# A change to a kernel

A Trainium2 kernel in raw Bass. Each change is traced through the code before it is run; then its result is given, and at the end why.

## The inputs

From the reference program:

~~~python
kernel_name = 'mk_seq_postln_d1_jaxref_r8_72d564'
_drawn_inputs = setup_inputs
def setup_inputs(seed: int=0):
    np.random.seed(seed)
    _w = jnp.asarray
    def _L0_attn_setup():
        import jax, jax.numpy as jnp
        import numpy as np
        EMBED_DIM = 256
        NUM_HEADS = 16
        HEAD_DIM = EMBED_DIM // NUM_HEADS
        BASE = 10000.0
        def rotate_half(x):
            half = x.shape[-1] // 2
            x1, x2 = (x[..., :half], x[..., half:])
            return jnp.concatenate([-x2, x1], axis=-1)
        def apply_rope(x, base=BASE):
            S, Dh = (x.shape[-2], x.shape[-1])
            inv_freq = 1.0 / base ** (jnp.arange(0, Dh, 2, dtype=jnp.float32) / Dh)
            t = jnp.arange(S, dtype=jnp.float32)
            freqs = jnp.einsum('i,j->ij', t, inv_freq)
            emb = jnp.concatenate([freqs, freqs], axis=-1)
            return x * jnp.cos(emb) + rotate_half(x) * jnp.sin(emb)
        key = jax.random.key(seed)
        ks = jax.random.split(key, 9)
        B, S, D = (2, 256, EMBED_DIM)
        xavier = lambda k, shape: jax.random.uniform(k, shape, jnp.float32, -1.0, 1.0) * float(np.sqrt(6.0 / (shape[0] + shape[1])))
        return {'x': jax.random.normal(ks[0], (B, S, D), jnp.float32), 'q_w': xavier(ks[1], (D, D)), 'k_w': xavier(ks[2], (D, D)), 'v_w': xavier(ks[3], (D, D)), 'q_b': jnp.zeros((D,), jnp.float32), 'k_b': jnp.zeros((D,), jnp.float32), 'v_b': jnp.zeros((D,), jnp.float32), 'out_w': xavier(ks[4], (D, D)), 'out_b': jnp.zeros((D,), jnp.float32)}
    _L0_attn_in = _L0_attn_setup()
    def _L0_ffn_setup():
        import jax, jax.numpy as jnp
        import numpy as np
        B, S, H, E, I, TOPK = (1, 128, 256, 16, 128, 2)
        SCALE = 1.0
        key = jax.random.key(seed)
        k0, k1, k2, k3 = jax.random.split(key, 4)
        hidden_states = jax.random.normal(k0, (B, S, H), dtype=jnp.float32)
        gate_w = jax.random.normal(k1, (E, H), dtype=jnp.float32) * 0.02
        gate_up_proj = jax.random.normal(k2, (E, H, 2 * I), dtype=jnp.float32) / np.sqrt(H)
        down_proj = jax.random.normal(k3, (E, I, H), dtype=jnp.float32) / np.sqrt(I)
        return {'hidden_states': hidden_states, 'gate_w': gate_w, 'gate_up_proj': gate_up_proj, 'down_proj': down_proj}
    _L0_ffn_in = _L0_ffn_setup()
    _d = {'L0_attn_x': _L0_attn_in['x'], 'L0_attn_q_w': _L0_attn_in['q_w'], 'L0_attn_k_w': _L0_attn_in['k_w'], 'L0_attn_v_w': _L0_attn_in['v_w'], 'L0_attn_q_b': _L0_attn_in['q_b'], 'L0_attn_k_b': _L0_attn_in['k_b'], 'L0_attn_v_b': _L0_attn_in['v_b'], 'L0_attn_out_w': _L0_attn_in['out_w'], 'L0_attn_out_b': _L0_attn_in['out_b'], 'L0_ffn_gate_w': _L0_ffn_in['gate_w'], 'L0_ffn_gate_up_proj': _L0_ffn_in['gate_up_proj'], 'L0_ffn_down_proj': _L0_ffn_in['down_proj']}
    _x0 = _d['L0_attn_x']
    _d['L0_attn_x'] = jax.random.normal(jax.random.fold_in(jax.random.key(seed), 1), (16, 256, 256), dtype=_x0.dtype)
    del _x0
    return _d
def setup_inputs(seed=0):
    import zlib
    import numpy as np
    out = dict(_drawn_inputs(seed))
    spreads = {'L0_attn_q_b': (0.0, 0.1),
     'L0_attn_k_b': (0.0, 0.1),
     'L0_attn_v_b': (0.0, 0.1),
     'L0_attn_out_b': (0.0, 0.1)}
    factors = {}
    for name, (base, spread) in spreads.items():
        noise = np.random.default_rng([zlib.crc32(name.encode()), seed]).standard_normal(out[name].shape)
        drawn = base * np.exp(spread * noise) if base else spread * noise
        out[name] = jnp.asarray(drawn.astype(out[name].dtype))
    for name, factor in factors.items():
        out[name] = (out[name] * factor).astype(out[name].dtype)
    return out
~~~

## The kernel

This version passes the check below. Parts that the changes do not touch are left out, as marked.

~~~python
from contextlib import ExitStack
import concourse.bass as bass
import numpy as np
from concourse import mybir
ALU = mybir.AluOpType
ACT = mybir.ActivationFunctionType
AX = mybir.AxisListType
F32 = mybir.dt.float32
BF16 = mybir.dt.bfloat16
F16 = mybir.dt.float16
I32 = mybir.dt.int32
P = 128
B, S, D = 16, 256, 256
H, DH = 16, 16
E, I, TOPK = 16, 128, 2
TOK = B * S
TILES = TOK // P
KC = D // P
ST = S // P
EPS = 1e-5
SCALE = float(DH) ** -0.5
NBLK = (TOK * TOPK + E * (P - 1)) // P
NBLK += NBLK % 2
# ... lines 24 to 29 stand in the diff
_at = 0
for _name, _n in (("ident", P), ("before", P), ("cos", ST * P), ("sin", ST * P), ("rev", E), ("full", TILES),
                  ("lower", E * E), ("iota", P), ("blocks", NBLK), ("token", TILES)):
    CONST[_name] = (_at, _at + _n)
    _at += _n
NCONST = _at
UNITS = [
    (0, "qk0", 0), (0, "pv0", 3), (0, "lg", 5), (0, "mt3", 3),
# ... lines 38 to 45 left out
NAMES = [u[1] for u in UNITS]
LAG = {u[1]: u[2] for u in UNITS}
BANK = {name: n % 2 for n, name in enumerate(NAMES)}
# ... lines 49 to 60 left out
def build(nc, x, xT, wqkT, wvT, woT, gateT, bqk, bv, bo, gup, down, const, out):
# ... lines 62 to 68 left out
    with ExitStack() as ctx:
        def sb(name, shape, dt=F32):
            return ctx.enter_context(nc.sbuf_tensor(name, shape, dt))
        def sem(name):
            return ctx.enter_context(nc.semaphore(name))
        cst = sb("cst", [P, NCONST])
        def c(name):
            a, b = CONST[name]
            return cst[:, a:b]
        ident16 = sb("ident16", [P, P], BF16)
        before16 = sb("before16", [P, P], BF16)
        ones16 = sb("ones16", [P, P], BF16)
        iota16 = sb("iota16", [P, P], F16)
        blocks16 = sb("blocks16", [P, NBLK], F16)
# ... lines 83 to 97 left out
        planes = sb("planes", [P, 2, ST, 3, 2 * D], BF16)
        planesT = sb("planesT", [P, 4, 3, S], BF16)
        stacks = sb("stacks", [P, 2, 2, 2, 8, S], BF16)
        V = sb("V", [P, 2, ST, H, 32])
# ... lines 102 to 107 left out
        attn = sb("attn", [P, ST, D])
        attnT = sb("attnT", [P, KC, S])
        y = sb("y", [P, ST, D])
# ... lines 111 to 113 left out
        rstd = sb("rstd", [P, ST])
        x1 = sb("x1", [P, 2, ST, D])
        x1T = sb("x1T", [P, KC, S])
        logits = sb("logits", [P, TILES, E])
        wgu = sb("wgu", [P, KC, E, 2 * I])
        late = stacks[:].rearrange("p a b c h t -> p (a b c h t)").bitcast(F32)
        wgu_flat = wgu[:].rearrange("p c e f -> p c (e f)")
# ... lines 121 to 133 stand in the diff
        w_top = sb("w_top", [P, 2, TILES])
        chosen16 = sb("chosen16", [P, TILES, E], BF16)
        counts = sb("counts", [P, 4, E])
        slot_f = sb("slot_f", [P, 2, TILES])
# ... lines 138 to 151 stand in the diff
        interT = sb("interT", [P, 2, P])
        yb = sb("yb", [P, 4, D])
        slot_cur = sb("slot_cur", [P, 2, TOPK, GT], I32)
        z = sb("z", [P, 2, GT, D])
        z_stats = sb("z_stats", [P, 2, GT, 6])
        z_moments = sb("z_moments", [P, 2, GT, 2])
        z_var = sb("z_var", [P, 2, GT])
        z_rs = sb("z_rs", [P, 2, GT])
        ps_score = ctx.enter_context(nc.psum_tensor("ps_score", [P, 2, 4, S], F32))
        ps_max = ctx.enter_context(nc.psum_tensor("ps_max", [P, 2, ST, S], F32))
        ps_unit = ctx.enter_context(nc.psum_tensor("ps_unit", [P, 2, 512], F32))
        s_const, s_wqk, s_w, s_experts = (sem("const_loaded"), sem("qk_weights_loaded"), sem("weights_loaded"),
                                          sem("experts_loaded"))
        s_setup, s_setup_pool = sem("setup_vector"), sem("setup_pool")
        s_xqk = [sem(f"xT_qk_loaded{u}") for u in range(2)]
        s_xv = [sem(f"xT_v_loaded{u}") for u in range(2)]
        s_xn = [sem(f"xn_loaded{u}") for u in range(2)]
        s_stack = [sem(f"stack_half_loaded{u}") for u in range(2)]
        s_mrows = [sem(f"max_rows_loaded{g}") for g in range(4)]
        s_x1_out = sem("x1_written")
        filled = {n: sem(f"filled_{n}") for n in NAMES}
        emptied = {n: sem(f"emptied_{n}") for n in NAMES}
        s_score, s_exp = sem("score_pair_filled"), sem("exp_pair_done")
        s_max, s_red = sem("max_head_filled"), sem("max_head_reduced")
        s_mhi, s_mpl = sem("max_high_plane"), sem("max_planes_done")
        s_rope = sem("rope_step")
        s_xb, s_inv = sem("x_with_bias"), sem("sums_inverted")
        s_stats, s_mom, s_ve, s_rstd, s_x1 = (sem("ln_stats"), sem("ln_moments"), sem("ln_var_eps"),
# ... lines 180 to 187 stand in the diff
        s_it, s_ite = sem("interT_filled"), sem("interT_emptied")
        s_y, s_ye = sem("block_y_filled"), sem("block_y_emptied")
        s_ys = [sem(f"block_y_written{u}") for u in range(4)]
        s_slc, s_yt = sem("slots_copied"), [[sem(f"y_gathered{u}_{n}") for n in range(GT)] for u in range(2)]
        s_x1b = [sem(f"x1_reloaded{u}") for u in range(2)]
        s_z, s_zs, s_zm, s_zv, s_zr, s_o = (sem("z_step"), sem("z_stats"), sem("z_moments"), sem("z_var_eps"),
                                            sem("z_rstd"), sem("out_done"))
        s_out = [sem(f"out_written{u}") for u in range(2)]
        def unit(name, dt=F32):
            bank = ps_unit[:, BANK[name], :]
            return bank if dt == F32 else bank.bitcast(dt)
        def wait_bank(pe, i, name):
            n = NAMES.index(name)
            for back in range(1, len(UNITS) * (MAXLAG + 2)):
# ... lines 202 to 204 left out
                if BANK[other] == BANK[name] and runs(turn, LAG[other]):
                    if isinstance(turn, int) and turn < 0:
                        return
                    pe.wait_ge(emptied[other], turn - LAG[other] + 1)
                    return
        def is_filled(engine, i, name):
            engine.wait_ge(filled[name], i - LAG[name] + 1)
        def was_emptied(engine, i, name):
# ... lines 213 to 218 stand in the diff
        X = AX.X
        block = ctx.enter_context(nc.Block())
        @block.sync
        def _(sp):
            sp.dma_start(xT_qk[:, 0], xT_c[:, :, 0:S]).then_inc(s_xqk[0], 16)
            sp.dma_start(wqk[:], wqkT.rearrange("(c p) n -> p c n", p=P)).then_inc(s_wqk, 16)
            sp.dma_start(bqk_sb[:], bqk).then_inc(s_wqk, 16)
            sp.dma_start(cst[:], const).then_inc(s_const, 16)
            for dst, src in ((wv[:], wvT.rearrange("(c p) n -> p c n", p=P)),
                             (wo[:], woT.rearrange("(c p) n -> p c n", p=P)),
                             (gw[:], gateT.rearrange("(c p) n -> p c n", p=P)), (bv_sb[:], bv), (bo_sb[:], bo)):
                sp.dma_start(dst, src).then_inc(s_w, 16)
            def stack_plane(b, u, hh, l):
                for j in range(3 - l):
                    at = STACK_AT[j] + l * DH
                    sp.dma_start(stacks[at:at + DH, u, 0, hh], planesT[:, hh, l, :]).then_inc(s_stack[hh], 16)
                for r in range(3 - l):
                    at = STACK_AT[l] + r * DH
                    sp.dma_start(stacks[at:at + DH, u, 1, hh], planesT[:, 2 + hh, l, :]).then_inc(s_stack[hh], 16)
            def body(i, u):
                if runs(i + 1, 0):
                    if not isinstance(i, int) or i >= 1:
                        sp.wait_ge(filled["qk1"], i)
                    sp.dma_start(xT_qk[:, 1 - u], xT_c[:, :, bass.ds((i + 1) * S, S)]).then_inc(s_xqk[1 - u], 16)
                if runs(i, 1):
                    if not isinstance(i, int) or i >= 3:
                        sp.wait_ge(filled["vv"], i - 2)
                    sp.dma_start(xT_v[:, 1 - u], xT_c[:, :, bass.ds((i - 1) * S, S)]).then_inc(s_xv[1 - u], 16)
                if runs(i, 3):
                    if not isinstance(i, int) or i >= 5:
                        sp.wait_ge(s_xb, i - 4)
                    sp.dma_start(xn[:, 1 - u], x_t[:, bass.ds((i - 3) * ST, ST), :]).then_inc(s_xn[1 - u], 16)
                if runs(i, 1):
                    for l in range(3):
                        was_emptied(sp, i, f"tp{l}")
                        if l == 0 and runs(i, 3):
                            sp.wait_ge(s_score, 8 * (i - 3) + 4)
                        stack_plane(i - 1, 1 - u, 0, l)
                    if runs(i, 3):
                        sp.wait_ge(s_score, 8 * (i - 3) + 8)
                    for l in range(3):
                        stack_plane(i - 1, 1 - u, 1, l)
                if runs(i, 4):
                    sp.wait_ge(s_x1, ST * (i - 4) + ST)
                    sp.dma_start(x1_t[:, bass.ds((i - 4) * ST, ST), :], x1[:, u]).then_inc(s_x1_out, 16)
                if isinstance(i, int) and i == 2:
                    for chunk in range(KC):
                        sp.dma_start(wgu[:, chunk], gup[:, chunk * P:(chunk + 1) * P, :].rearrange("e p f -> p e f")
                                     ).then_inc(s_experts, 16)
                if isinstance(i, int) and i == B + 2:
                    sp.wait_ge(s_score, 8 * B)
                    sp.dma_start(wdn, down.rearrange("e p h -> p e h")).then_inc(s_experts, 16)
            iterations(sp, body)
            with sp.Fori(0, NBLK // 4) as trip:
                for u in range(4):
                    b = 4 * trip + u
                    sp.wait_ge(s_ye, b + 1)
                    sp.dma_start(ys_t[:, bass.ds(b, 1), :], yb[:, u:u + 1, :]).then_inc(s_ys[u], 16)
            def reload(g, u):
                sp.dma_start(x1b[:, u], x1_t[:, bass.ds(GT * g, GT), :]).then_inc(s_x1b[u], 16)
# ... lines 279 to 285 stand in the diff
                for u in range(2):
                    g = 2 * trip + u
                    sp.wait_ge(s_z, 2 * GT * g + 2 * GT)
                    reload(g + 2, u)
                    store(g, u)
            store(GROUPS - 2, 0)
            for n in range(0, GT, 2):
                t = TILES - GT + n
                sp.wait_ge(s_o, t + 2)
                sp.dma_start(out_t[:, t:t + 2, :], o[:, 1, n:n + 2]).then_inc(s_out[1], 16)
            sp.wait_ge(s_out[0], 16 * GROUPS // 2)
            sp.wait_ge(s_out[1], 16 * (GROUPS // 2 - 1 + GT // 2))
        @block.gpsimd
        def _(pool):
# ... lines 300 to 305 left out
            def rope(i, u, t):
# ... lines 307 to 315 left out
                pool.wait_ge(emptied[f"qk{t}"], i + 1)
                pool.tensor_tensor(a4, q4, cos, ALU.mult).then_inc(s_rope, 1)
                for lo, other in ((0, h), (h, 0)):
                    pool.tensor_tensor(b4[:, :, lo:lo + h], q4[:, :, other:other + h],
                                       sin[:, lo:lo + h].unsqueeze(1).to_broadcast([P, 4, h]),
                                       ALU.mult).then_inc(s_rope, 1)
                pool.wait_ge(s_rope, n + 3)
                pool.tensor_tensor(rope_a[:], rope_a[:], rope_b[:], ALU.add).then_inc(s_rope, 1)
# ... lines 324 to 327 left out
                pool.tensor_scalar(planes[:, u, t, 0], rope_a[:], 1.0, 0.0, ALU.mult, ALU.add).then_inc(s_rope, 1)
                pool.wait_ge(s_rope, n + 5)
                pool.tensor_tensor(rope_b[:], rope_a[:], planes[:, u, t, 0], ALU.subtract).then_inc(s_rope, 1)
                pool.wait_ge(s_rope, n + 6)
                apart(pool)
                pool.tensor_scalar(planes[:, u, t, 1], rope_b[:], 1.0, 0.0, ALU.mult, ALU.add).then_inc(s_rope, 1)
                pool.wait_ge(s_rope, n + 7)
                pool.tensor_tensor(planes[:, u, t, 2], rope_b[:], planes[:, u, t, 1], ALU.subtract).then_inc(s_rope, 1)
            def body(i, u):
                if runs(i, 4):
                    b = i - 4
                    pool.wait_ge(s_xn[u], 8 * (b - u) + 16)
                    if not isinstance(i, int) or i >= 5:
                        pool.wait_ge(emptied["op"], b)
                    pool.tensor_tensor(xb[:], xn[:, u], bo_sb[:].unsqueeze(1).to_broadcast([P, ST, D]),
                                       ALU.add).then_inc(s_xb, 1)
                if runs(i, 0):
                    rope(i, u, 0)
                if runs(i, 4):
                    pool.wait_ge(s_mom, ST * b + ST)
                    apart(pool)
                    pool.tensor_scalar(vareps[:], moments[:, :, 1], 1.0, EPS, ALU.mult, ALU.add).then_inc(s_ve, 1)
                    pool.wait_ge(s_ve, b + 1)
                    pool.tensor_tensor(rstd[:], vareps[:], half_neg[:, 0:ST], ALU.pow).then_inc(s_rstd, 1)
# ... lines 352 to 358 stand in the diff
                    pool.wait_ge(s_idc, group + 1)
                if not first:
                    pool.wait_ge(s_xt, b - 7)
                apart(pool)
                pool.indirect_dma_start(out=xg[:, u, :], out_offset=None, in_=x1_dram,
                                        in_offset=bass.IndirectOffsetOnAxis(ap=id_cur[:, u:u + 1], axis=0)
# ... lines 365 to 367 left out
            with pool.Fori(0, NBLK // 8 - 1) as trip:
                for u in range(8):
                    gather(8 * trip + (8 + u), u, 2 * trip + (2 + u // 4), False)
            for u in range(4):
                pool.wait_ge(s_ys[u], 16 * NBLK // 4)
            def top(g, u, first):
                pool.wait_ge(s_slc, g + 1)
                for n in range(GT):
                    if not first:
                        pool.wait_ge(s_z, 2 * GT * (g - 2) + 4 * (n // 2) + 4)
# ... lines 378 to 382 left out
            def z_rstd(g, u):
                pool.wait_ge(s_zm, GT * g + GT)
                apart(pool)
                pool.tensor_scalar(z_var[:, u], z_moments[:, u, :, 1], 1.0, EPS, ALU.mult, ALU.add).then_inc(s_zv, 1)
# ... lines 387 to 398 left out
        def _(act):
            def empty(i, name, dst, src):
                is_filled(act, i, name)
                nc.scalar.copy(dst, src).then_inc(emptied[name], 1)
            def exp(b, pair, first):
                slot = pair % 4
                act.wait_ge(s_score, 8 * b + pair + 1)
                if pair >= 4:
                    act.wait_ge(filled[f"pv{(pair - 4) // 2}"], b + 1)
                elif not first:
# ... lines 409 to 414 stand in the diff
                        exp(i - lag, pair, isinstance(i, int) and i == lag)
                    for s, name, ulag in UNITS:
                        if s != step or not runs(i, ulag):
                            continue
                        if name[:2] == "pv":
                            g = int(name[2])
                            if not isinstance(i, int) or i >= 5:
                                act.wait_ge(filled["tr1"], i - 4)
                            empty(i, name, outT[:, 1 - u, g, :], unit(name)[:, 0:S])
                        elif name[:2] == "mt":
# ... lines 425 to 429 left out
                        elif name[:2] == "tp":
                            l = int(name[2])
                            if not isinstance(i, int) or i >= 2:
                                for half in s_stack:
                                    act.wait_ge(half, 16 * STACK_DMAS * (i - 1))
                            empty(i, name, planesT[:, :, l, :], unit(name, BF16).rearrange("p (c t) -> p c t", c=4))
                        elif name == "at":
# ... lines 437 to 446 stand in the diff
                act.wait_ge(s_xt, b + 1)
                if not isinstance(b, int) or b >= 2:
                    act.wait_ge(s_gu, b - 1)
                nc.scalar.copy(xgT[:, u].rearrange("p c t -> p (c t)"), ps_score[:, 0, 2 * u, :]).then_inc(s_xte, 1)
            def silu(b, u):
                act.wait_ge(s_gu, b + 1)
                if not isinstance(b, int) or b >= 2:
                    act.wait_ge(s_in, b - 1)
                nc.scalar.activation(sg[:, u, :], ps_score[:, 1, 2 * u, 0:P], ACT.Silu).then_inc(s_sg, 1)
            def blk(k, u8, trip8):
                full = not isinstance(k, int)
                if u8 % 4 == 0 and (full or k + 4 < NBLK) and (full or k > 0):
                    ids_copy(2 * trip8 + (u8 // 4 + 1), (u8 // 4 + 1) % 2)
                if full or k < NBLK:
                    xT_out(k, u8 % 2)
                if full or 0 <= k - 1 < NBLK:
# ... lines 463 to 467 left out
            with act.Fori(0, NBLK // 8 - 2) as trip:
                for u8 in range(8):
                    blk(8 * trip + (8 + u8), u8, trip + 1)
            for k in range(NBLK - 8, NBLK + 1):
                blk(k, k % 8, k // 8)
            def slots_copy(g, u, first):
# ... lines 474 to 479 stand in the diff
                for u in range(2):
                    slots_copy(2 * trip + (2 + u), u, False)
        @block.vector
        def _(dve):
            V_ = nc.vector
            V_.memset(ones16[:], 1.0).then_inc(s_setup, 1)
            pair = float(np.array([0x3F803F80], np.uint32).view(np.float32)[0])
# ... lines 487 to 490 left out
            V_.tensor_copy(before16[:], c("before")).then_inc(s_setup, 1)
            V_.tensor_copy(iota16[:], c("iota")).then_inc(s_setup, 1)
            V_.tensor_copy(blocks16[:], c("blocks")).then_inc(s_setup, 1)
# ... lines 494 to 496 left out
            def reduce_head(b, h):
                dve.wait_ge(s_max, 16 * b + h + 1)
                V_.tensor_reduce(negmax[:, :, h], ps_max[:, h % 2], X, ALU.max, negate=True).then_inc(s_red, 1)
# ... lines 500 to 505 left out
            def unit_out(i, u, name):
# ... lines 507 to 517 left out
                elif name[:2] == "tr":
# ... lines 519 to 522 left out
                    V_.tensor_tensor(attn[:, t].rearrange("p (h d) -> p h d", h=H), r[:, :, 0:DH],
                                     inv[:, t, :].unsqueeze(2).to_broadcast([P, H, DH]), ALU.mult).then_inc(emptied[name], 1)
                elif name == "op":
                    dve.wait_ge(s_xb, b + 1)
                    V_.tensor_tensor(y[:], unit(name).rearrange("p (t d) -> p t d", t=ST), xb[:],
                                     ALU.add).then_inc(emptied[name], 1)
# ... lines 529 to 535 left out
                elif name == "lg":
                    V_.tensor_copy(logits[:, bass.ds(b * ST, ST), :],
                                   unit(name)[:, 0:ST * E].rearrange("p (t e) -> p t e", t=ST)).then_inc(emptied[name], 1)
            def normalise(b, u, first):
# ... lines 540 to 543 left out
                for t in range(ST):
                    V_.tensor_scalar(x1[:, u, t, :], y[:, t, :], moments[:, t, 0:1], rstd[:, t:t + 1],
                                     ALU.subtract, ALU.mult).then_inc(s_x1, 1)
            def body(i, u):
                for step in range(8):
                    units = [name for s, name, lag in UNITS if s == step and runs(i, lag)]
                    for n in range(max(2, len(units))):
                        if n < 2 and runs(i, 2):
                            reduce_head(i - 2, 2 * step + n)
                            if n == 1 and step % 2:
                                max_planes(i - 2, step // 2)
                        if n < len(units) and units[n][:2] in ("qk", "vv", "tr", "op", "lg"):
# ... lines 556 to 630 stand in the diff
                    dve.wait_ge(s_it, b - 1)
                V_.tensor_tensor(inter[:, u, :], ps_score[:, 1, 2 * u, I:2 * I], sg[:, u, :], ALU.mult).then_inc(s_in, 1)
            def interT_out(b, u):
                dve.wait_ge(s_it, b + 1)
                if not isinstance(b, int) or b >= 2:
                    dve.wait_ge(s_y, b - 1)
                V_.tensor_copy(interT[:, u, :], ps_max[:, u, 0, 0:P]).then_inc(s_ite, 1)
            def y_out(b, u, u4):
                dve.wait_ge(s_y, b + 1)
                if not isinstance(b, int) or b >= 4:
                    dve.wait_ge(s_ys[u4], 4 * (b - u4))
                V_.tensor_copy(yb[:, u4, :], ps_unit[:, u, 0:D]).then_inc(s_ye, 1)
            def blk(k, u4):
                full = not isinstance(k, int)
# ... lines 645 to 700 left out
        def _(pe):
            T = nc.tensor
            ident = c("ident")
            def scores(b, pair, par, first):
# ... lines 705 to 708 left out
                for n in range(2):
                    head = 2 * pair + n
                    for kt in range(ST):
                        mm = T.matmul(ps_score[:, pair % 2, 2 * n + kt, :],
# ... lines 713 to 715 left out
            def max_scores(b, head, par, first):
# ... lines 717 to 720 left out
                for qt in range(ST):
                    mm = T.matmul(ps_max[:, head % 2, qt, :],
# ... lines 723 to 725 left out
            def fill(i, u, name):
                b, par = i - LAG[name], (u + LAG[name]) % 2
                wait_bank(pe, i, name)
                if name[:2] == "qk":
                    t = int(name[2])
                    pe.wait_ge(s_xqk[par], 8 * (b - par) + 16)
                    for k in range(KC):
                        mm = T.matmul(unit(name), xT_qk[:, par, k, t * P:(t + 1) * P], wqk[:, k, :],
                                      start=(k == 0), stop=(k == KC - 1))
                elif name == "vv":
                    pe.wait_ge(s_xv[par], 8 * (b - par) + 16)
                    for t in range(ST):
                        for k in range(KC):
                            mm = T.matmul(unit(name)[:, t * D:(t + 1) * D], xT_v[:, par, k, t * P:(t + 1) * P],
                                          wv[:, k, :], start=(k == 0), stop=(k == KC - 1))
                elif name[:2] == "tp":
# ... lines 742 to 744 left out
                    for t in range(ST):
                        for q in range(4):
                            mm = T.transpose(out4[:, q, t * P:(t + 1) * P], planes[:, par, t, l, q * P:(q + 1) * P],
                                             ident16[:])
                elif name[:2] == "mt":
                    g = int(name[2])
                    pe.wait_ge(s_mpl, 4 * b + g + 1)
                    for qt in range(ST):
                        mm = T.transpose(unit(name, BF16)[0:8, qt * P:(qt + 1) * P],
                                         mplanes[:, g, qt].rearrange("p l h -> p (l h)"), ident16[:])
                elif name[:2] == "pv":
# ... lines 756 to 758 left out
                    for kt in range(ST):
                        for n in range(4):
                            pair = 2 * g + n // 2
                            mm = T.matmul(unit(name)[32 * n:32 * n + 32, 0:S], V[:, par, kt, 4 * g + n, :],
                                          probs[:, pair % 4, 2 * (n % 2) + kt, :], start=(kt == 0), stop=(kt == ST - 1))
                elif name[:2] == "tr":
                    t = int(name[2])
                    was_emptied(pe, b + LAG["pv3"], "pv3")
                    for g in range(4):
                        mm = T.transpose(unit(name)[:, g * P:(g + 1) * P], outT[:, par, g, t * P:(t + 1) * P], ident)
                elif name in ("at", "xt"):
# ... lines 770 to 774 left out
                    for k in range(KC):
                        for t in range(ST):
                            mm = T.transpose(unit(name)[:, k * S + t * P:k * S + (t + 1) * P],
                                             src[:, t, k * P:(k + 1) * P], ident)
                elif name in ("op", "lg"):
                    before, lhs, w, n = ("at", attnT, wo, D) if name == "op" else ("xt", x1T, gw, E)
                    was_emptied(pe, b + LAG[before], before)
                    for t in range(ST):
                        for k in range(KC):
# ... lines 784 to 789 stand in the diff
                    pe.wait_ge(s_const, 16)
                    pe.wait_ge(s_setup, 6)
                    pe.wait_ge(s_setup_pool, 3)
                for step in range(8):
                    units = [name for s, name, lag in UNITS if s == step and runs(i, lag)]
                    lag, pair = (3, step + 2) if step < 6 else (2, step - 6)
                    if runs(i, lag):
                        scores(i - lag, pair, (u + lag) % 2, isinstance(i, int) and i == lag == 2)
                    for n in range(max(2, len(units))):
                        if n < 2 and runs(i, 2):
# ... lines 800 to 822 stand in the diff
                return pe.value_load(be_i[0:1, bass.ds(b, 1)], min_val=0, max_val=(E - 1) * D)
            def blk(k, u8):
                full = not isinstance(k, int)
                if full or 0 <= k - 3 < NBLK:
                    w_down = loaded[u8 - 3] if u8 >= 2 and (full or k < NBLK) else expert(k - 3)
                if full or 0 <= k - 1 < NBLK:
                    w_up = loaded[u8 - 1] = expert(k - 1)
                if full or k < NBLK:
# ... lines 831 to 834 left out
                    for n in range(KC):
                        mm = T.transpose(ps_score[:, 0, 2 * u, n * P:(n + 1) * P], xg[:, u8, n * P:(n + 1) * P], ident)
                    mm.then_inc(s_xt, 1)
                if full or 0 <= k - 1 < NBLK:
# ... lines 839 to 842 left out
                    for n in range(KC):
                        mm = T.matmul(ps_score[:, 1, 2 * u, :], xgT[:, u, n, :],
                                      wgu_flat[:, n, bass.ds(w_up, 2 * I)],
                                      start=(n == 0), stop=(n == KC - 1))
                    mm.then_inc(s_gu, 1)
                if full or 0 <= k - 2 < NBLK:
# ... lines 849 to 852 left out
                    T.transpose(ps_max[:, u, 0, 0:P], inter[:, u, :], ident).then_inc(s_it, 1)
# ... lines 854 to 868 left out
def constants():
    a = np.zeros((P, NCONST), np.float32)
    def put(name, v):
        lo, hi = CONST[name]
# ... lines 873 to 924 left out
~~~

## The check

Each version is built for the chip and then run in the instruction-level simulator with its race detector on. The run must end, and the outputs must be finite and agree with the reference within bounds. A version can fail by a data race, a semaphore race, a deadlock, NaN or inf, wrong values, a read of memory that it has not written, or a refusal by the build. The simulator fills memory that was never written with NaN and refuses most reads of bytes that still belong to an earlier tile.

## Change 1, to the kernel above

~~~diff
--- before.py
+++ after.py
@@ -24,6 +24,7 @@
 ID0 = TOK // 2
 GT = 4
 GROUPS = TILES // GT
+EARLY = 2 * (B - 2)
 QROWS = 6 * DH
 SROWS = QROWS + 2
 CONST = {}
@@ -121,13 +122,12 @@
         wdn_flat = late[:, 0:E * D]
         wdn = wdn_flat.rearrange("p (e h) -> p e h", e=E)
         y_top = late[:, E * D:2 * E * D].rearrange("p (u a k h) -> p u a k h", u=2, a=GT, k=TOPK)
+        planes_f = planes[:].rearrange("p u t l n -> p (u t l n)").bitcast(F32)
+        R = TILES * E
+        r_p, r_a, r_b, r_oh0, r_oh1, r_c = (planes_f[:, n * R:(n + 1) * R].rearrange("p (t e) -> p t e", e=E)
+                                            for n in range(6))
+        r_oh = (r_oh0, r_oh1)
         probs_f = probs[:].rearrange("p a b s -> p (a b s)")
-        R = TILES * E
-        r_p = probs_f[:, 0:R].rearrange("p (t e) -> p t e", e=E)
-        r_a = probs_f[:, R:2 * R].rearrange("p (t e) -> p t e", e=E)
-        r_b = probs_f[:, 2 * R:3 * R].rearrange("p (t e) -> p t e", e=E)
-        r_oh = [probs_f[:, (3 + k) * R:(4 + k) * R].rearrange("p (t e) -> p t e", e=E) for k in range(2)]
-        r_big = probs_f[:, 5 * R:5 * R + NBLK * E]
         x1b = probs_f[:, 0:2 * GT * D].rearrange("p (u a h) -> p u a h", u=2, a=GT)
         o = probs_f[:, 2 * GT * D:4 * GT * D].rearrange("p (u a h) -> p u a h", u=2, a=GT)
         col = sb("col", [P, 8, TILES])
@@ -138,14 +138,15 @@
         slot_i = sb("slot_i", [P, 2, TILES], I32)
         part_i = sb("part_i", [P, 2, 2, TILES], I32)
         part_f = sb("part_f", [P, 2, 2, TILES])
-        oh_in = sb("oh_in", [P, 4, P], F16)
-        oh_blk = sb("oh_blk", [P, 4, NBLK], F16)
+        base_f = sb("base_f", [P, 2, TILES])
+        oh_in = late[:, E * D:2 * E * D].bitcast(F16).rearrange("p (t k n) -> p t k n", t=TILES, k=TOPK)
+        oh_blk = sb("oh_blk", [P, TOPK, 8, NBLK], F16)
         ids_f = sb("ids_f", [P, NBLK])
         ids_i = sb("ids_i", [P, NBLK], I32)
         be_f = sb("be_f", [1, NBLK])
         be_i = sb("be_i", [1, NBLK], I32)
         id_cur = sb("id_cur", [P, 8], I32)
-        xg = planes[:].rearrange("p u t l n -> p (u t l n)").bitcast(F32)[:, 0:8 * D].rearrange("p (a h) -> p a h", a=8)
+        xg = probs_f[:, 2 * GT * D:2 * GT * D + 8 * D].rearrange("p (a h) -> p a h", a=8)
         xgT = sb("xgT", [P, 2, KC, P])
         sg = sb("sg", [P, 2, I])
         inter = sb("inter", [P, 2, I])
@@ -180,8 +181,10 @@
                                              sem("ln_rstd"), sem("x1_done"))
         s_rexp, s_r = sem("router_exp"), sem("router_step")
         s_pos = sem("positions_filled")
-        s_oh, s_ohu = sem("one_hots_done"), sem("one_hots_used")
-        s_route = sem("routing_done")
+        s_chosen, s_place = sem("experts_chosen"), sem("places_known")
+        s_ohin, s_blocks = sem("place_one_hots_done"), sem("blocks_known")
+        s_oh, s_ohu = [sem(f"block_one_hots_done{k}") for k in range(TOPK)], sem("one_hots_used")
+        s_ids, s_be, s_slots = sem("ids_ready"), sem("block_experts_ready"), sem("slots_ready")
         s_idc, s_xg = sem("block_ids_copied"), [sem(f"rows_gathered{u}") for u in range(8)]
         s_xt, s_xte = sem("block_xT_filled"), sem("block_xT_emptied")
         s_gu, s_sg, s_in = sem("gate_up_filled"), sem("gate_silu_done"), sem("inter_done")
@@ -213,6 +216,12 @@
             engine.wait_ge(emptied[name], i - LAG[name] + 1)
         def apart(engine):
             engine.nop(nofuse=True)
+        def block_one_hot(engine, ops, t, k):
+            if t >= 8:
+                engine.wait_ge(s_ohu, TOPK * (t - 8) + k + 1)
+            apart(engine)
+            ops.tensor_scalar(oh_blk[:, k, t % 8], blocks16[:], part_f[:, 0, k, t:t + 1],
+                              c("token")[:, t:t + 1], ALU.is_equal, ALU.mult).then_inc(s_oh[k], 1)
         N_W_DMA = 5
         STACK_DMAS = 12
         STACK_AT = (0, 3 * DH, 5 * DH)
@@ -279,7 +288,7 @@
             def store(g, u):
                 sp.wait_ge(s_o, GT * g + GT)
                 sp.dma_start(out_t[:, bass.ds(GT * g, GT), :], o[:, u]).then_inc(s_out[u], 16)
-            sp.wait_ge(s_route, 3)
+            sp.wait_ge(s_be, 1)
             for g in range(2):
                 reload(g, g)
             with sp.Fori(0, GROUPS // 2 - 1) as trip:
@@ -352,7 +361,17 @@
                 if runs(i, 0):
                     rope(i, u, 1)
             iterations(pool, body)
-            pool.wait_ge(s_route, 3)
+            pool.wait_ge(s_score, 8 * B)
+            for part, (lo, hi) in enumerate(((0, EARLY), (EARLY, TILES))):
+                pool.wait_ge(s_place, part + 1)
+                for t in range(lo, hi):
+                    for k in range(TOPK):
+                        apart(pool)
+                        pool.tensor_scalar(oh_in[:, t, k], iota16[:], part_f[:, 1, k, t:t + 1], None,
+                                           ALU.is_equal).then_inc(s_ohin, 1)
+            pool.wait_ge(s_blocks, 1)
+            for t in range(TILES):
+                block_one_hot(pool, pool, t, 1)
             pool.wait_ge(s_x1_out, 16 * B)
             def gather(b, u, group, first):
                 if u % 4 == 0:
@@ -409,6 +428,8 @@
                     act.wait_ge(filled[f"pv{(pair + 4) // 2}"], b)
                 nc.scalar.activation(probs[:, slot], ps_score[:, pair % 2], ACT.Exp, scale=SCALE).then_inc(s_exp, 1)
             def body(i, u):
+                if isinstance(i, int) and i == B + 2:
+                    router_exp(0, EARLY)
                 for step in range(8):
                     lag, pair = (3, step + 2) if step < 6 else (2, step - 6)
                     if runs(i, lag):
@@ -437,10 +458,12 @@
                             empty(i, name, attnT[:], unit(name).rearrange("p (c t) -> p c t", c=KC))
                         elif name == "xt":
                             empty(i, name, x1T[:], unit(name).rearrange("p (c t) -> p c t", c=KC))
+            def router_exp(lo, hi):
+                act.wait_ge(emptied["lg"], hi // ST)
+                nc.scalar.activation(r_p[:, lo:hi], logits[:, lo:hi], ACT.Exp, scale=-1.0).then_inc(s_rexp, 1)
             iterations(act, body)
-            act.wait_ge(emptied["lg"], B)
-            nc.scalar.activation(r_p, logits[:], ACT.Exp, scale=-1.0).then_inc(s_rexp, 1)
-            act.wait_ge(s_route, 3)
+            router_exp(EARLY, TILES)
+            act.wait_ge(s_ids, 1)
             def ids_copy(g, h):
                 nc.scalar.copy(id_cur[:, 4 * h:4 * h + 4], ids_i[:, bass.ds(4 * g, 4)]).then_inc(s_idc, 1)
             def xT_out(b, u):
@@ -474,6 +497,7 @@
                 if not first:
                     act.wait_ge(s_z, 2 * GT * (g - 1))
                 nc.scalar.copy(slot_cur[:, u], slot_i[:, :, bass.ds(GT * g, GT)]).then_inc(s_slc, 1)
+            act.wait_ge(s_slots, 1)
             slots_copy(0, 0, True)
             slots_copy(1, 1, True)
             with act.Fori(0, GROUPS // 2 - 1) as trip:
@@ -556,75 +580,108 @@
                             unit_out(i, u, units[n])
                     if step == 5 and runs(i, 4):
                         normalise(i - 4, u, isinstance(i, int) and i < 6)
+                    if isinstance(i, int):
+                        early_routing(i, step)
+            step_no = [0]
+            def done(ins):
+                step_no[0] += 1
+                ins.then_inc(s_r, 1)
+                dve.wait_ge(s_r, step_no[0])
+            def row(n, lo, hi):
+                return col[:, n, lo:hi]
+            def over_e(a, n):
+                return a.unsqueeze(2).to_broadcast([P, n, E])
+            def router_probs(lo, hi):
+                dve.wait_ge(s_rexp, 1 if lo == 0 else 2)
+                done(V_.tensor_scalar(r_a[:, lo:hi], r_p[:, lo:hi], 1.0, None, ALU.add))
+                done(V_.reciprocal(r_b[:, lo:hi], r_a[:, lo:hi]))
+                done(V_.reduce_sum(row(0, lo, hi), r_b[:, lo:hi], X))
+                done(V_.reciprocal(row(1, lo, hi), row(0, lo, hi)))
+                done(V_.tensor_tensor(r_p[:, lo:hi], r_b[:, lo:hi], over_e(row(1, lo, hi), hi - lo), ALU.mult))
+            def choose(lo, hi, k):
+                rev = c("rev").unsqueeze(1).to_broadcast([P, hi - lo, E])
+                done(V_.tensor_reduce(row(2 + k, lo, hi), r_p[:, lo:hi], X, ALU.max))
+                done(V_.tensor_tensor(r_a[:, lo:hi], r_p[:, lo:hi], over_e(row(2 + k, lo, hi), hi - lo), ALU.is_equal))
+                done(V_.tensor_tensor(r_b[:, lo:hi], r_a[:, lo:hi], rev, ALU.mult))
+                done(V_.tensor_reduce(row(4, lo, hi), r_b[:, lo:hi], X, ALU.max))
+                done(V_.tensor_tensor(r_oh[k][:, lo:hi], rev, over_e(row(4, lo, hi), hi - lo), ALU.is_equal))
+                if k == 0:
+                    done(V_.scalar_tensor_tensor(out=r_p[:, lo:hi], in0=r_oh[0][:, lo:hi], scalar=-4.0,
+                                                 in1=r_p[:, lo:hi], op0=ALU.mult, op1=ALU.add))
+                else:
+                    V_.tensor_tensor(chosen16[:, lo:hi], r_oh[0][:, lo:hi], r_oh[1][:, lo:hi], ALU.add).then_inc(s_chosen, 1)
+            def places(lo, hi):
+                n = hi - lo
+                dve.wait_ge(s_pos, 1 if lo == 0 else 3)
+                pos = ps_max[:, 0].rearrange("p t s -> p (t s)").rearrange("p (t e) -> p t e", e=E)[:, lo:hi]
+                V_.tensor_tensor(r_a[:, lo:hi], pos, r_oh[0][:, lo:hi], ALU.mult).then_inc(s_r, 1)
+                V_.tensor_tensor(r_b[:, lo:hi], pos, r_oh[1][:, lo:hi], ALU.mult).then_inc(s_r, 1)
+                step_no[0] += 2
+                dve.wait_ge(s_r, step_no[0])
+                V_.reduce_sum(slot_f[:, 0, lo:hi], r_a[:, lo:hi], X).then_inc(s_r, 1)
+                V_.reduce_sum(slot_f[:, 1, lo:hi], r_b[:, lo:hi], X).then_inc(s_r, 1)
+                step_no[0] += 2
+                dve.wait_ge(s_r, step_no[0])
+                done(V_.tensor_copy(slot_i[:, :, lo:hi], slot_f[:, :, lo:hi]))
+                V_.tensor_scalar(part_i[:, 0, :, lo:hi], slot_i[:, :, lo:hi], 7, None, ALU.arith_shift_right).then_inc(s_r, 1)
+                V_.tensor_scalar(part_i[:, 1, :, lo:hi], slot_i[:, :, lo:hi], P - 1, None, ALU.bitwise_and).then_inc(s_r, 1)
+                step_no[0] += 2
+                dve.wait_ge(s_r, step_no[0])
+                V_.tensor_copy(part_f[:, 1, :, lo:hi], part_i[:, 1, :, lo:hi]).then_inc(s_place, 1)
+                done(V_.tensor_copy(part_f[:, 0, :, lo:hi], part_i[:, 0, :, lo:hi]))
+            def early_routing(i, step):
+                if (i, step) == (B + 2, 1):
+                    router_probs(0, EARLY)
+                elif (i, step) == (B + 2, 3):
+                    choose(0, EARLY, 0)
+                elif (i, step) == (B + 2, 5):
+                    choose(0, EARLY, 1)
+                elif (i, step) == (B + 3, 5):
+                    places(0, EARLY)
             iterations(dve, body)
-            step = [0]
-            def done(ins):
-                step[0] += 1
-                ins.then_inc(s_r, 1)
-                dve.wait_ge(s_r, step[0])
-            def row(n):
-                return col[:, n, :]
-            def over_e(a):
-                return a.unsqueeze(2).to_broadcast([P, TILES, E])
-            rev = c("rev").unsqueeze(1).to_broadcast([P, TILES, E])
-            dve.wait_ge(s_rexp, 1)
-            done(V_.tensor_scalar(r_a, r_p, 1.0, None, ALU.add))
-            done(V_.reciprocal(r_b, r_a))
-            done(V_.reduce_sum(row(0), r_b, X))
-            done(V_.reciprocal(row(1), row(0)))
-            done(V_.tensor_tensor(r_p, r_b, over_e(row(1)), ALU.mult))
-            for k in range(TOPK):
-                done(V_.tensor_reduce(row(2 + k), r_p, X, ALU.max))
-                done(V_.tensor_tensor(r_a, r_p, over_e(row(2 + k)), ALU.is_equal))
-                done(V_.tensor_tensor(r_b, r_a, rev, ALU.mult))
-                done(V_.tensor_reduce(row(4), r_b, X, ALU.max))
-                done(V_.tensor_tensor(r_oh[k], rev, over_e(row(4)), ALU.is_equal))
-                if k == 0:
-                    done(V_.scalar_tensor_tensor(out=r_p, in0=r_oh[0], scalar=-4.0, in1=r_p, op0=ALU.mult, op1=ALU.add))
-            V_.tensor_tensor(chosen16[:], r_oh[0], r_oh[1], ALU.add).then_inc(s_route, 1)
-            done(V_.tensor_tensor(row(5), row(2), row(3), ALU.add))
-            done(V_.reciprocal(row(6), row(5)))
-            for k in range(TOPK):
-                done(V_.tensor_tensor(w_top[:, k, :], row(2 + k), row(6), ALU.mult))
+            router_probs(EARLY, TILES)
+            choose(EARLY, TILES, 0)
+            choose(EARLY, TILES, 1)
             dve.wait_ge(s_pos, 2)
-            cmp = r_big[:, 0:E * TILES].rearrange("p (e j) -> p e j", e=E)
+            cmp = r_c.rearrange("p t e -> p (t e)").rearrange("p (e j) -> p e j", e=E)
             done(V_.tensor_copy(counts[:, 3, :], ps_max[:, 1, 0, 0:E]))
             done(V_.tensor_tensor(cmp, counts[:, 3, :].unsqueeze(2).to_broadcast([P, E, TILES]),
                                   c("full").unsqueeze(1).to_broadcast([P, E, TILES]), ALU.is_gt))
+            places(EARLY, TILES)
             done(V_.reduce_sum(counts[:, 0, :], cmp, X))
-            low = r_big[:, 0:E * E].rearrange("p (e f) -> p e f", e=E)
+            low = r_c[:, 0:E]
             done(V_.tensor_tensor(low, counts[:, 0, :].unsqueeze(1).to_broadcast([P, E, E]),
                                   c("lower").rearrange("p (e f) -> p e f", e=E), ALU.mult))
             done(V_.reduce_sum(counts[:, 1, :], low, X))
+            before = counts[:, 1, :].unsqueeze(1).to_broadcast([P, TILES, E])
+            V_.tensor_tensor(r_a, before, r_oh[0], ALU.mult).then_inc(s_r, 1)
+            V_.tensor_tensor(r_b, before, r_oh[1], ALU.mult).then_inc(s_r, 1)
+            step_no[0] += 2
+            dve.wait_ge(s_r, step_no[0])
+            V_.reduce_sum(base_f[:, 0, :], r_a, X).then_inc(s_r, 1)
+            V_.reduce_sum(base_f[:, 1, :], r_b, X).then_inc(s_r, 1)
+            step_no[0] += 2
+            dve.wait_ge(s_r, step_no[0])
+            V_.tensor_tensor(part_f[:, 0], part_f[:, 0], base_f[:], ALU.add).then_inc(s_blocks, 1)
+            dve.wait_ge(s_blocks, 1)
+            for t in range(TILES):
+                block_one_hot(dve, V_, t, 0)
             done(V_.tensor_tensor(counts[:, 2, :], counts[:, 0, :], counts[:, 1, :], ALU.add))
-            done(V_.scalar_tensor_tensor(out=r_a, in0=counts[:, 1, :].unsqueeze(1).to_broadcast([P, TILES, E]),
-                                         scalar=float(P), in1=ps_max[:, 0].rearrange("p t s -> p (t s)").rearrange("p (t e) -> p t e", e=E),
-                                         op0=ALU.mult, op1=ALU.add))
-            for k in range(TOPK):
-                done(V_.tensor_tensor(r_b, r_a, r_oh[k], ALU.mult))
-                done(V_.reduce_sum(slot_f[:, k, :], r_b, X))
-            done(V_.tensor_copy(slot_i[:], slot_f[:]))
-            done(V_.tensor_scalar(part_i[:, 0], slot_i[:], 7, None, ALU.arith_shift_right))
-            done(V_.tensor_scalar(part_i[:, 1], slot_i[:], P - 1, None, ALU.bitwise_and))
-            done(V_.tensor_copy(part_f[:], part_i[:]))
-            ends = r_big[0:1, 0:NBLK * E].rearrange("p (b e) -> p b e", e=E)
+            dve.wait_ge(s_ohu, TILES * TOPK)
+            done(V_.tensor_scalar(ids_f[:], ps_unit[:, 0, 0:NBLK], float(ID0), None, ALU.add))
+            V_.tensor_copy(ids_i[:], ids_f[:]).then_inc(s_ids, 1)
+            ends = probs_f[0:1, 0:NBLK * E].rearrange("p (b e) -> p b e", e=E)
             done(V_.tensor_tensor(ends, c("blocks")[0:1].unsqueeze(2).to_broadcast([1, NBLK, E]),
                                   counts[0:1, 2, :].unsqueeze(1).to_broadcast([1, NBLK, E]), ALU.is_ge))
             done(V_.reduce_sum(be_f[:], ends, X))
-            V_.tensor_scalar(be_i[:], be_f[:], float(E - 1), float(D), ALU.min, ALU.mult).then_inc(s_route, 1)
-            n = 0
-            for t in range(TILES):
-                for k in range(TOPK):
-                    if n >= 4:
-                        dve.wait_ge(s_ohu, n - 3)
-                    V_.tensor_scalar(oh_in[:, n % 4], iota16[:], part_f[:, 1, k, t:t + 1], None,
-                                     ALU.is_equal).then_inc(s_oh, 1)
-                    V_.tensor_scalar(oh_blk[:, n % 4], blocks16[:], part_f[:, 0, k, t:t + 1],
-                                     c("token")[:, t:t + 1], ALU.is_equal, ALU.mult).then_inc(s_oh, 1)
-                    n += 1
-            dve.wait_ge(s_ohu, TILES * TOPK)
-            done(V_.tensor_scalar(ids_f[:], ps_unit[:, 0, 0:NBLK], float(ID0), None, ALU.add))
-            V_.tensor_copy(ids_i[:], ids_f[:]).then_inc(s_route, 1)
+            V_.tensor_scalar(be_i[:], be_f[:], float(E - 1), float(D), ALU.min, ALU.mult).then_inc(s_be, 1)
+            done(V_.scalar_tensor_tensor(out=slot_f[:], in0=base_f[:], scalar=float(P), in1=slot_f[:],
+                                         op0=ALU.mult, op1=ALU.add))
+            V_.tensor_copy(slot_i[:], slot_f[:]).then_inc(s_slots, 1)
+            done(V_.tensor_tensor(col[:, 5], col[:, 2], col[:, 3], ALU.add))
+            done(V_.reciprocal(col[:, 6], col[:, 5]))
+            for k in range(TOPK):
+                done(V_.tensor_tensor(w_top[:, k, :], col[:, 2 + k], col[:, 6], ALU.mult))
             def gated(b, u):
                 dve.wait_ge(s_sg, b + 1)
                 if not isinstance(b, int) or b >= 2:
@@ -784,6 +841,30 @@
                             mm = T.matmul(unit(name)[:, t * n:(t + 1) * n], lhs[:, k, t * P:(t + 1) * P], w[:, k, :],
                                           start=(k == 0), stop=(k == KC - 1))
                 mm.then_inc(filled[name], 1)
+            pos = ps_max[:, 0].rearrange("p t s -> p (t s)")
+            count = ps_max[:, 1, 0, 0:E]
+            def position(lhs, t, lo, hi, start, stop):
+                return T.matmul(pos[:, lo * E:hi * E].rearrange("p (t e) -> p t e", e=E), lhs,
+                                chosen16[:, t:t + 1, :].to_broadcast([P, hi - lo, E]), start=start, stop=stop)
+            def early_positions():
+                pe.wait_ge(s_chosen, 1)
+                T.matmul(pos[:, 0:EARLY * E], before16[:], chosen16[:, 0:EARLY].rearrange("p t e -> p (t e)"),
+                         start=True, stop=False)
+                for t in range(EARLY - 1):
+                    mm = position(ones16[:], t, t + 1, EARLY, False, t == EARLY - 2)
+                mm.then_inc(s_pos, 1)
+                for t in range(EARLY):
+                    position(ones16[:], t, EARLY, TILES, t == 0, False)
+                    T.matmul(count, ones16[:], chosen16[:, t, :], start=(t == 0), stop=False)
+            def later_positions():
+                pe.wait_ge(s_chosen, 2)
+                for t in range(EARLY, TILES):
+                    mm = T.matmul(count, ones16[:], chosen16[:, t, :], start=False, stop=(t == TILES - 1))
+                mm.then_inc(s_pos, 1)
+                for t in range(EARLY, TILES - 1):
+                    position(ones16[:], t, t + 1, TILES, False, False)
+                T.matmul(pos[:, EARLY * E:], before16[:], chosen16[:, EARLY:].rearrange("p t e -> p (t e)"),
+                         start=False, stop=True).then_inc(s_pos, 1)
             def body(i, u):
                 if isinstance(i, int) and i == 1:
                     pe.wait_ge(s_w, 16 * N_W_DMA)
@@ -800,23 +881,19 @@
                             max_scores(i - 2, 2 * step + n, u, isinstance(i, int) and i == 2 and step == 0)
                         if n < len(units):
                             fill(i, u, units[n])
+                    if isinstance(i, int) and (i, step) == (B + 3, 3):
+                        early_positions()
             pe.wait_ge(s_wqk, 32)
             iterations(pe, body)
-            pe.wait_ge(s_route, 1)
-            pos = ps_max[:, 0].rearrange("p t s -> p (t s)")
-            T.matmul(pos, before16[:], chosen16[:].rearrange("p t e -> p (t e)"), start=True, stop=False)
-            for t in range(TILES - 1):
-                after = TILES - 1 - t
-                mm = T.matmul(pos[:, (t + 1) * E:].rearrange("p (t e) -> p t e", e=E), ones16[:],
-                              chosen16[:, t:t + 1, :].to_broadcast([P, after, E]), start=False, stop=(after == 1))
-            mm.then_inc(s_pos, 1)
+            later_positions()
             for t in range(TILES):
-                mm = T.matmul(ps_max[:, 1, 0, 0:E], ones16[:], chosen16[:, t, :], start=(t == 0), stop=(t == TILES - 1))
-            mm.then_inc(s_pos, 1)
-            for n in range(TILES * TOPK):
-                pe.wait_ge(s_oh, 2 * n + 2)
-                T.matmul(ps_unit[:, 0, 0:NBLK], oh_in[:, n % 4], oh_blk[:, n % 4], start=(n == 0),
-                         stop=(n == TILES * TOPK - 1)).then_inc(s_ohu, 1)
+                for k in range(TOPK):
+                    n = TOPK * t + k
+                    pe.wait_ge(s_ohin, n + 1)
+                    pe.wait_ge(s_oh[k], t + 1)
+                    T.matmul(ps_unit[:, 0, 0:NBLK], oh_in[:, t, k], oh_blk[:, k, t % 8], start=(n == 0),
+                             stop=(n == TILES * TOPK - 1)).then_inc(s_ohu, 1)
+            pe.wait_ge(s_be, 1)
             pe.wait_ge(s_experts, 16 * (KC + 1))
             loaded = {}
             def expert(b):
~~~

### Trace

1. The hunks, in order.
 - `EARLY = 2 * (B - 2)` = 28 tiles of TILES = 32.
 - The router buffers `r_p` to `r_c` move from `probs_f` to `planes_f`.
 - `base_f` is new, `oh_in` becomes a view of `late`, `oh_blk` becomes [P, 2, 8, NBLK], and `xg` moves into `probs_f`.
 - `s_route` and the old `s_oh` split into `s_chosen`, `s_place`, `s_ohin`, `s_blocks`, `s_oh[k]`, `s_ids`, `s_be`, `s_slots`.
 - Sync waits on `s_be`. Pool builds all `oh_in` and the k = 1 block one-hots.
 - Act runs `router_exp` in two parts, the first at i = 18.
 - Vector routes tiles 0 to 27 inside iterations 18 and 19, and the rest afterwards.
 - PE gains `early_positions` at (19, 3) and `later_positions`.

2. Sizes. NBLK = (8192 + 2032) // 128 = 79, made 80. `planes` holds 2·2·3·512 = 6144 bf16, which is 3072 fp32; six buffers of R = 512 fill it exactly. `late` is 8192 fp32, so its upper half is 8192 fp16 = 32·2·128 for `oh_in`. `xg` takes `probs_f[2048:4096]`, the range `o` already had. `oh_blk` grows from 640 to 2560 bytes, `oh_in` gives back 1024, and `base_f` adds 256: about 1.1 KiB net. The total cannot be formed.

3. Is `planes` free when Act writes `r_p[:, 0:28]` at i = 18? `rope` runs under `runs(i, 0)`, last at i = 15. The lag-1 transposes that read its planes run at i = 16, and Act empties those after `is_filled`. Act's own earlier waits therefore order the write.

4. Does `act.wait_ge(emptied["lg"], 14)` at the head of i = 18 deadlock? The fourteenth `lg` is b = 13, lag 5, in step 0 of i = 18. PE reaches it after `scores(15, 2)` and `pv0`. These need exps of pairs 0 and 1, issued at i = 17 steps 6 and 7. `pv0` and `lg` are in banks 1 and 0, and `qk0` does not run, so each bank's previous user is in iteration 17. Nothing there needs Act's work in iteration 18, so Vector empties `lg` and the exp proceeds.

5. Vector at (18, 1) waits `s_rexp >= 1`, chooses at steps 3 and 5, and raises `s_chosen`. PE waits for it at (19, 3); Vector waits for `s_pos >= 1` at (19, 5). No edge runs backwards.

6. Accumulation in `ps_max[:, 0]`, 512 fp32, one bank. The first early matmul has `start=True` on columns 0:448; t = 0 to 26 add the triangle. Then `position(ones16, t, EARLY, TILES, t == 0, False)` has a second `start=True`, on columns 448:512. Does it destroy the first group? As the Trainium skill's PSUM page states, it clears bits, not data, and no later matmul touches 0:448: `later_positions` writes columns from 464 with the ones matrix and 448:512 with `before16`. Sums stay right. `count` lies in the next bank with one start at t = 0.

7. Bank sharing is the delicate spot. `mm.then_inc(s_pos, 1)` fires after t = 26, and PE then writes columns 448:512 of the same bank 28 times. Vector's `places(0, EARLY)` reads columns 0:448 after `s_pos >= 1`. The PSUM page says two engines on one bank and quadrant collide even at disjoint columns. Does anything else order them? `places` comes in step 5, after `unit_out` of steps 4 and 5 and `normalise(15)`. If the `op` unit stands in step 4 or 5, Vector's wait for that fill follows every early matmul, since matmuls complete in program order. `normalise` needs `y` from `op`, so `op` stands no later than step 5; the sequence `tr0`, `tr1`, `at`, `op` starts after step 0. Its exact step is in the left-out UNITS lines. If it is at step 3 or earlier, no printed line separates the accesses.

8. Other PSUM reads: `counts` is copied at `s_pos >= 2` from the count bank, while PE writes only the position bank. `places(28, 32)` waits for 3, the last position write. `s_chosen` = 2 is raised after `places(0, 28)` on Vector, so later writes cannot meet that read.

9. `oh_in` over `stacks`: Pool waits `s_score >= 128`, the last score matmul. Max scores ended at i = 17, earlier on PE. The `wdn` load uses the lower half of `late`. `y_top` refills the upper half only after blocks finish, past `s_ohu` = 64.

10. One-hot ring: for t = 8, k = 0 the wait is `s_ohu >= 1`; for t = 31, k = 1 it is 48. Matmul n = 2(t − 8) + k raises the count to exactly that. PE waits `s_ohin >= n + 1` and `s_oh[k] >= t + 1`. Each `s_oh[k]` has one incrementing engine, so no count is filled by another engine.

11. Values: block = (pos >> 7) + base and offset = pos & 127. Base counts whole blocks, so this equals the old slot split. `slot_f` becomes base·128 + pos, recopied to `slot_i` after its earlier readers were waited for. `cmp` needs 16·32 = 512 elements, which fits `r_c`.

12. Removed `s_route` waits. PE waits `s_be` before `value_load`; Act waits `s_ids` and later `s_slots`. Pool's first gather waits `s_idc`, which follows `s_ids`, hence `s_ohu` = 64 and all `pv` reads of `probs`. `ends` is in `probs_f[0:1, 0:1280]`; `x1b` reloads it after `s_be`, and `xg` starts at 2048. `o` over `xg` is written after Vector's last `y_out`, past every block transpose.

13. Operands: Pool reads only SBUF, its pointer scalars are both fp32, and token offsets within 2048 are exact in fp16. Chained Vector operations wait on `s_r`, and `s_blocks` covers `part_f`.

14. Weighing: counts, aliases and arithmetic close. The riskiest new access is Vector's read of the position bank beside PE's writes of columns 448:512. The line that would close it is the `op` fill wait, if `op` stands in step 4 or 5. A step-by-step chain `tr0`, `tr1`, `at`, `op` before `normalise` in step 5 makes step 4 plausible, though not shown. The forecast is a narrow pass, with a bank conflict as the main alternative.

Verdict before the run: it passes the check (chance of passing: 57 in 100).

### Result

The version failed with a data race.

~~~text
PsumBankConflict: PSUM bank conflict (core 0): DVE READ(ps_max) and the earlier PE WRITE(ps_max) both use PSUM bank 4, partitions 0-31, and nothing orders them: the earlier instruction is PE instruction #2611 and engine DVE is only synchronized with PE instructions through #2580.
Prior Instruction I-6988 :  PE Matmult out=[dt.float32@ps_max_set+448:[[1024, 128], [1, 64]]] in=[dt.bfloat16@chosen16_set+240:[[512, 128], [0, 4], [1, 16]], dt.bfloat16@ones16_set:[[128, 128], [1, 128]]] start_tensor_calc=False stop_tensor_calc=False tile_size=(128, 128) tile_position=(0, 0) 
Current Instruction I-3647 : DVE TensorTensor wait:S[positions_filled]>=1 out=[dt.float32@planes_set+512:[[3072, 128], [1, 448]]] in=[dt.float32@ps_max_set:[[1024, 128], [1, 448]], dt.float32@planes_set+1536:[[3072, 128], [1, 448]]] op=AluOpType.mult  update:S[router_step]++1
~~~

## Trying a fix

Step 7 of the trace found this. PE #2580 is the triangle's last matmul, which raises `s_pos`; #2611 is the unsignalled `position` for t = 15 (2580 + 1 + 30, columns 448:512). The signal must cover all early writes to bank 4, keeping its reader early.

~~~diff
--- before.py
+++ after.py
@@ -852,8 +852,9 @@
                          start=True, stop=False)
                 for t in range(EARLY - 1):
-                    mm = position(ones16[:], t, t + 1, EARLY, False, t == EARLY - 2)
+                    position(ones16[:], t, t + 1, EARLY, False, t == EARLY - 2)
+                for t in range(EARLY):
+                    mm = position(ones16[:], t, EARLY, TILES, t == 0, False)
                 mm.then_inc(s_pos, 1)
                 for t in range(EARLY):
-                    position(ones16[:], t, EARLY, TILES, t == 0, False)
                     T.matmul(count, ones16[:], chosen16[:, t, :], start=(t == 0), stop=False)
             def later_positions():
~~~

`s_pos` reaches 1 only after the last early write to the position bank; the count matmuls behind it use the next bank. `later_positions` writes bank 4 again only after `s_chosen` reaches 2, which follows `places(0, EARLY)` on Vector. Counts stay 1, 2, 3, no tile grows, and PE needs nothing from `places` before the signal, so no cycle appears. The remaining risk is a second fault in the large change, such as a left-out alias. Chance of passing: 77 in 100.

The patched version passed the check.

The run confirms that raising `s_pos` on the last early write to the position bank closes the conflict, and the check found no second fault; the patched version was not run on a chip. The patch cures the fault. It gives up the overlap of `places(0, EARLY)` with the 28 matmuls into columns 448:512. Issuing those in `later_positions`, after `s_chosen` reaches 2, looks possible too, but no run tested it.

## Why change 1 failed

The deciding rule, in the PSUM page of the Trainium skill, is that two engines must not use one bank and quadrant together, even at disjoint columns. Before change 1 `dve.wait_ge(s_pos, 2)` came after every position write, so Vector's reads followed them all. On a chip, by that page, an overlap in time raises `PSUM_COLLISION` and gives wrong reads; not run.

The trace in hindsight. Step 7 found the pair and the rule, then step 14 closed it on "if `op` stands in step 4 or 5" and "makes step 4 plausible". Nothing printed supported that placement. The message shows that no other Vector wait covered the writes; so the `op` fill preceded them.

The printed code already showed the weakness: `s_pos` is the only semaphore `places` waits on for these sums, and the loop that writes columns 448:512 came after its increment, with no further one until `later_positions`. An `op` wait in step 4 or 5 would have ordered the pair only by accident. With the dedicated semaphore raised too early, the forecast should have been the conflict.

Step 6 holds: the second `start=True` clears bits, not data, and the patched version, which keeps it, passed. The recounts in steps 2, 4 and 9 also hold.

To carry over. When a PSUM result is split so that one part is read early, check that every matmul into that bank and quadrant, not only those into the columns read, either comes before the semaphore increment or waits until the read is done, as `later_positions` does through `s_chosen`; or give the later part its own bank. Do not count on an unrelated wait whose position is not shown.
